# A change to a kernel

A Trainium2 kernel in raw Bass. Each change is traced through the code before it is run; then its result is given, and at the end why.

## The inputs

From the reference program:

~~~python
kernel_name = 'mk_adj_ffn_d1_adj_r2_6ab273'
~~~

The reference program's inputs, by name, type and shape:

~~~text
x: float32 [1354, 256]
adj: float32 [1354, 1354]
L0_gnn_Wq: float32 [256, 256]
L0_gnn_bq: float32 [256]
L0_gnn_Wk: float32 [256, 256]
L0_gnn_bk: float32 [256]
L0_gnn_Wv: float32 [256, 256]
L0_gnn_bv: float32 [256]
L0_ffn_router_w: float32 [256, 8]
L0_ffn_w1: float32 [8, 256, 1024]
L0_ffn_b1: float32 [8, 1024]
L0_ffn_w2: float32 [8, 1024, 256]
L0_ffn_b2: float32 [8, 256]
L0_ffn_gamma: float32 [8, 256]
L0_ffn_beta: float32 [8, 256]
~~~

## The kernel

This version passes the check below. Parts that the changes do not touch are left out, as marked.

~~~python
from contextlib import ExitStack
import numpy as np
import concourse.bass as bass
from concourse import mybir
F32 = mybir.dt.float32
I32 = mybir.dt.int32
F32R = mybir.dt.float32r
BF16 = mybir.dt.bfloat16
ALU = mybir.AluOpType
ACT = mybir.ActivationFunctionType
AX = mybir.AxisListType
P = 128
BANK = 512
LN_EPS = 1e-5
EXPERT_EPS = 1e-6
LEAST = -3.0e38
def block_kernel(nc, x, adj, wqT, wkT, wvT, bias_cols, bv, router_w, w1, b1, w2, norm_rows, out):
    N, D = x.shape
    E, _, F = w1.shape
    K = 2
    T = (N + P - 1) // P
    TAIL = N - (T - 1) * P
    NP = T * P
    DC = D // P
    FC = F // P
    HB = F // BANK
    SLOT_TILES = (K * N + E * (P - 1)) // P
    TK = T * K
    PARTS = 3
    TELL = SLOT_TILES + SLOT_TILES % 2
    HALVES = [(0, T // 2), (T // 2, T)]
    KEY_BANKS = [(b, min(BANK, N - b)) for b in range(0, N, BANK)]
    CHUNKS_PER_BANK = BANK // P
    QK_SCALE = float(D) ** -0.5 / 2
    xf_dram = nc.dram_tensor("xf_rows", (N, D), F32, kind="Internal").ap()
    sum_dram = nc.dram_tensor("sum_rows", (N + P, D), F32, kind="Internal").ap()
    with ExitStack() as ctx:
        arena_at = -(-nc.sbuf_base // 32) * 32
        ctx.enter_context(nc.sbuf_tensor("arena", [P, (nc.sbuf_usable_end - arena_at) // 64 * 64 // 4], F32))
        end = [arena_at]
        start_of = {}
        def place(name, shape, dt=F32, over=None):
            size = -(-int(np.prod(shape[1:])) * (2 if dt == BF16 else 4) // 32) * 32
            if over is None:
                at = end[0]
                end[0] += size
                assert end[0] <= nc.sbuf_usable_end, (name, end[0] - nc.sbuf_usable_end)
            else:
                base, skip = over if isinstance(over, tuple) else (over, 0)
                at = start_of[base] + skip
            start_of[name] = at
            start_of[name + " end"] = at + size
            return nc.alloc_sbuf_tensor_at(name, list(shape), dt, offset=at)
        def chain(base, things):
            made, last = [], base
            for name, shape, dt in things:
                made.append(place(name, shape, dt, over=last))
                last = name + " end"
            return made
        def sem(name):
            return ctx.enter_context(nc.semaphore(name))
        psum = ctx.enter_context(nc.psum_tensor("psum", [P, 8, BANK], F32))
        w1_sb = place("w1_sb", [P, E, DC, F])
        w2_sb = place("w2_sb", [P, E, FC, D])
        x_res = place("x_res", [P, T, D])
# ... lines 66 to 68 left out
        adj_sb = place("adj_sb", [P, 2, N])
        prob = place("prob", [P, N])
        pT_hi = place("pT_hi", [P, T, P], F32R)
# ... lines 72 to 77 left out
        LATE = E // 2
# ... lines 79 to 83 left out
        assert start_of["xnT end"] <= start_of["prob end"]
        b1_rows, before, ones, member = chain("wqkv", [
            ("b1_rows", [E, F], F32),
            ("before", [P, P], BF16),
            ("ones", [P, P], BF16), ("member", [P, T, E], BF16)])
        assert start_of["member end"] <= start_of["wqkv end"]
        b1_tiles = place("b1_tiles", [P, SLOT_TILES, FC], over="bv_rows")
        assert start_of["b1_tiles end"] <= start_of["bv_rows end"]
        stats = place("stats", [P, 6])
        moments = place("moments", [P, 2])
# ... lines 94 to 117 left out
        lower = place("lower", [P, E, E])
        tile_expert_i = place("tile_expert_i", [P, SLOT_TILES], I32)
        expert_hot = place("expert_hot", [E, SLOT_TILES])
        slot_row = place("slot_row", [P, SLOT_TILES], I32)
        slot_token = place("slot_token", [P, SLOT_TILES], I32)
        slot_gate = place("slot_gate", [P, SLOT_TILES])
        row_now = place("row_now", [P, 1], I32)
        token_now = place("token_now", [P, 1], I32)
        (row_hot, blk_hot, hot, best, rest, is_best, where_best, slot_base, slot_pick, slot_f, slot_i, slot_low_i,
         slot_blk_i, slot_low, slot_blk, tile_cmp, tiles_of, start_cmp, block_start, expert_cmp, tile_expert,
         blk_is, slot_tmp, gate_tmp, gates, gate_hi, gate_lo) = chain("qT", [
            ("row_hot", [P, TK, P], F32R),
            ("blk_hot", [P, TK, PARTS, TELL], F32R),
            ("hot", [P, T, K, E], F32), ("best", [P, T, K], F32), ("rest", [P, T, E], F32),
            ("is_best", [P, T, E], F32), ("where_best", [P, T], F32), ("slot_base", [P, T, E], F32),
            ("slot_pick", [P, TK, E], F32), ("slot_f", [P, TK], F32), ("slot_i", [P, TK], I32),
            ("slot_low_i", [P, TK], I32), ("slot_blk_i", [P, TK], I32), ("slot_low", [P, TK], F32),
            ("slot_blk", [P, TK], F32), ("tile_cmp", [P, E, T], F32), ("tiles_of", [P, E], F32),
            ("start_cmp", [P, E, E], F32), ("block_start", [P, E], F32),
            ("expert_cmp", [P, SLOT_TILES, E - 1], F32), ("tile_expert", [P, SLOT_TILES], F32),
            ("blk_is", [P, TK, TELL], F32), ("slot_tmp", [P, SLOT_TILES], F32),
            ("gate_tmp", [P, 3, T], F32), ("gates", [P, T, K], F32), ("gate_hi", [P, TK], F32R),
            ("gate_lo", [P, TK], F32)])
        assert start_of["gate_lo end"] <= start_of["v_hi end"]
        NORM_RING = XB_RING = 4
        norm_sb, w1_hi_odd, w1_lo_odd, hT_sb, xb_slot, y_out = chain("x_res", [
            ("norm_sb", [P, NORM_RING, 3, D], F32),
            ("w1_hi_odd", [P, DC, F], F32R), ("w1_lo_odd", [P, DC, F], F32R), ("hT_sb", [P, 2, FC, P], F32),
            ("xb_slot", [P, XB_RING, D], F32), ("y_out", [P, D], F32)])
        assert start_of["y_out end"] <= start_of["adj_sb"]
        w1_hi_even, w1_lo_even, x_slot, xT_hi, xT_lo, y_sum, y_mid = chain("adj_sb", [
            ("w1_hi_even", [P, DC, F], F32R), ("w1_lo_even", [P, DC, F], F32R), ("x_slot", [P, D], F32),
            ("xT_hi", [P, DC, P], F32R), ("xT_lo", [P, DC, P], F32R), ("y_sum", [P, D], F32), ("y_mid", [P, D], F32)])
        assert start_of["y_mid end"] <= start_of["pT_hi end"]
        w1_hi, w1_lo = (w1_hi_even, w1_hi_odd), (w1_lo_even, w1_lo_odd)
        x0_loaded = sem("x0_loaded")
        x_loaded = sem("x_loaded")
        w_loaded = sem("w_loaded")
        small_loaded = sem("small_loaded")
        adj_loaded = [sem("adj_loaded_even"), sem("adj_loaded_odd")]
        b1_loaded = sem("b1_loaded")
        expert_loaded = sem("expert_loaded")
        late_loaded = sem("late_loaded")
        xf_stored = sem("xf_stored")
        x1_stored = sem("x1_stored")
        norm_loaded = sem("norm_loaded")
        x_gathered = sem("x_gathered")
        sum_added = sem("sum_added")
        out_stored = sem("out_stored")
        pad_zeroed = sem("pad_zeroed")
        iotas = sem("iotas")
        consts = sem("consts")
        routing_consts = sem("routing_consts")
# ... lines 171 to 194 left out
        xfT_done = sem("xfT_done")
        xfT_ready = sem("xfT_ready")
        logits_done = sem("logits_done")
        logit_ready = sem("logit_ready")
        gap_ready = sem("gap_ready")
        gap_exp = sem("gap_exp")
        member_ready = sem("member_ready")
        rank_done = sem("rank_done")
        hot_ready = sem("hot_ready")
        expert_hot_ready = sem("expert_hot_ready")
        experts_ready = sem("experts_ready")
        b1_done = sem("b1_done")
        b1_ready = sem("b1_ready")
        slots_done = sem("slots_done")
        slots_ready = sem("slots_ready")
        token_ready = sem("token_ready")
        xb_ready = sem("xb_ready")
        xT_done = sem("xT_done")
        xT_hi_ready = sem("xT_hi_ready")
        xT_ready = sem("xT_ready")
        w1_hi_ready = sem("w1_hi_ready")
        w1_ready = sem("w1_ready")
        h_done = sem("h_done")
        hT_ready = sem("hT_ready")
        z_done = sem("z_done")
        z_read = sem("z_read")
        y_moments = sem("y_moments")
        y_rstd = sem("y_rstd")
        y_ready = sem("y_ready")
        index_ready = sem("index_ready")
        dve_setup = sem("dve_setup")
        moment_step = sem("moment_step")
        softmax_step = sem("softmax_step")
        finish_step = sem("finish_step")
        route_step = sem("route_step")
        y_step = sem("y_step")
        pool_step = sem("pool_step")
        block = ctx.enter_context(nc.Block())
        PT_PARTS = []
# ... lines 234 to 238 left out
        PT_BANKS = len(PT_PARTS)
        def turned(bank, at, a, b, rows):
            return psum[0:rows, 3 + bank, at:at + (b - a) * P]
        def chunks(tensor, a, b, rows):
            return tensor[0:rows, a:b, :].rearrange("p j n -> p (j n)")
        def row(a):
            return a.rearrange("p a d -> p (a d)")
        @block.sync
        def _(sp):
            sp.dma_start(x_res[:, 0, :], x[0:P, :]).then_inc(x0_loaded, 16)
            sp.dma_start(wqkv[:, 1], wkT.rearrange("(c p) o -> p c o", p=P)).then_inc(w_loaded, 16)
            sp.dma_start(wqkv[:, 2], wvT.rearrange("(c p) o -> p c o", p=P)).then_inc(w_loaded, 16)
            sp.dma_start(wqkv[:, 0], wqT.rearrange("(c p) o -> p c o", p=P)).then_inc(w_loaded, 16)
            sp.dma_start(x_res[:, 1:T - 1, :], x[P:(T - 1) * P, :].rearrange("(t p) d -> p t d", p=P))\
                .then_inc(x_loaded, 16)
            sp.wait_ge(pad_zeroed, 1)
            sp.dma_start(x_res[0:TAIL, T - 1, :], x[(T - 1) * P:N, :]).then_inc(x_loaded, 16)
            sp.dma_start(bias_qk[:], bias_cols).then_inc(small_loaded, 16)
            sp.dma_start(bv_rows[:, :], bv.rearrange("(a d) -> a d", a=1).broadcast_to((P, D)))\
                .then_inc(small_loaded, 16)
            sp.dma_start(router[:, :, :], router_w.rearrange("(c p) e -> p c e", p=P)).then_inc(small_loaded, 16)
            for u in range(2):
                sp.dma_start(adj_sb[:, u, :], adj[u * P:(u + 1) * P, :]).then_inc(adj_loaded[u], 16)
            with sp.Fori(0, E) as e:
                sp.dma_start(w1_sb[:, bass.ds(e, 1)], w1[bass.ds(e, 1)].rearrange("a (c p) f -> p a c f", p=P))\
                    .then_inc(expert_loaded, 16)
            sp.wait_ge(q_done, T)
            sp.dma_start(b1_rows[:], b1).then_inc(b1_loaded, 16)
            def load_w2(e, loaded):
                sp.dma_start(w2_sb[:, bass.ds(e, 1)], w2[bass.ds(e, 1)].rearrange("a (c p) d -> p a c d", p=P))\
                    .then_inc(loaded, 16)
            def store_tile(t, rows):
                sp.wait_ge(x1_ready, t + 1)
                sp.dma_start(sum_dram[bass.ds(t * P, rows), :], row(x_res[0:rows, bass.ds(t, 1), :]))\
                    .then_inc(x1_stored, 16)
                sp.wait_ge(xf_ready, t + 1)
                sp.dma_start(xf_dram[bass.ds(t * P, rows), :], xf_now[0:rows, :]).then_inc(xf_stored, 16)
            def load_adj(t, u, rows):
                sp.wait_ge(p_ready, t - 1)
                sp.dma_start(adj_sb[0:rows, u, :], adj[bass.ds(t * P, rows), :]).then_inc(adj_loaded[u], 16)
            assert 2 * LATE == E == T - 3
            with sp.Fori(0, LATE) as j:
# ... lines 281 to 285 left out
            load_adj(T - 1, (T - 1) % 2, TAIL)
            sp.dma_start(sum_dram[N:N + P, :], x_res[:, 0, :]).then_inc(x1_stored, 16)
            for t in range(E, T - 1):
                store_tile(t, P)
# ... lines 290 to 292 left out
            store_tile(T - 1, TAIL)
            sp.wait_ge(sum_added, 16 * SLOT_TILES)
            sp.dma_start(out, sum_dram[0:N, :]).then_inc(out_stored, 16)
            sp.wait_ge(out_stored, 16)
        @block.tensor
        def _(pe):
            pe.wait_ge(consts, 1)
            def turn_xn(t):
                pe.wait_ge(xn_ready, t + 1)
                for c in range(DC):
                    m = pe.transpose(psum[:, 0, c * P:(c + 1) * P], xn[:, c * P:(c + 1) * P], ident[:])
                m.then_inc(xnT_done, 1)
            def project(t, u):
                pe.wait_ge(xnT_ready, t + 1)
                for w, bank, done in ((1, 1 + u, kv_done), (0, 3 + u, q_done)):
                    if w == 1:
                        for c in range(DC):
                            pe.matmul(psum[:, bank, D:2 * D], xnT[:, u, c, :], wqkv[:, 2, c, :],
                                      start=(c == 0), stop=(c == DC - 1))
                    for o in range(DC):
                        for c in range(DC):
                            m = pe.matmul(psum[:, bank, o * P:(o + 1) * P], wqkv[:, w, c, o * P:(o + 1) * P],
                                          xnT[:, u, c, :], start=(c == 0), stop=(c == DC - 1))
                    m.then_inc(done, 1)
# ... lines 317 to 333 left out
            def scores(t):
                pe.wait_ge(q_ready, t + 1)
                for b, (k0, kn) in enumerate(KEY_BANKS):
                    for c in range(DC):
                        for j, (q, k) in enumerate(((q_hi, k_hi), (q_hi, k_lo), (q_lo, k_hi))):
                            m = pe.matmul(psum[:, b, 0:kn], q[:, c, :], k[:, c, k0:k0 + kn],
                                          start=(c == 0 and j == 0), stop=(c == DC - 1 and j == 2))
                m.then_inc(s_done, 1)
            def turn_probs(t):
                pe.wait_ge(p_ready, t + 1)
                for j in range(T):
                    rows = min(P, N - j * P)
                    a = j % CHUNKS_PER_BANK * P
                    m = pe.transpose(psum[0:rows, 3 + j // CHUNKS_PER_BANK, a:a + P],
                                     prob[:, j * P:j * P + rows], ident[:])
                m.then_inc(pT_done, 1)
            def weigh(p, v, first, last):
                for j in range(T):
                    rows = min(P, N - j * P)
                    m = pe.matmul(psum[:, 6, 0:D], p[0:rows, j, :], v[0:rows, j, :],
                                  start=(first and j == 0), stop=(last and j == T - 1))
                return m
            def weigh_high(t):
                pe.wait_ge(pT_hi_ready, PT_BANKS * t + PT_BANKS)
                weigh(pT_hi, v_hi, True, False)
                weigh(pT_hi, v_lo, False, False)
            def weigh_low(t):
                pe.wait_ge(pT_lo_ready, t + 1)
                weigh(pT_lo, v_hi, False, True).then_inc(pv_done, 1)
            def turn_xf(t):
                pe.wait_ge(xf_ready, t + 1)
                for c in range(DC):
                    m = pe.transpose(psum[:, 7, c * P:(c + 1) * P], xf_now[:, c * P:(c + 1) * P], ident[:])
                m.then_inc(xfT_done, 1)
            def logits(t):
                pe.wait_ge(xfT_ready, t + 1)
                for c in range(DC):
                    m = pe.matmul(psum[:, 7, D:D + E], xfT[:, c, :], router[:, c, :],
                                  start=(c == 0), stop=(c == DC - 1))
                m.then_inc(logits_done, 1)
# ... lines 374 to 385 left out
            weigh_low(1)
            with pe.Fori(2, T - 1) as t:
                turn_probs(t)
                scores(t + 1)
# ... lines 390 to 405 left out
            members = member[:].rearrange("p t e -> p (t e)")
            pe.matmul(psum[:, 0, 0:flat], before[:], members, start=True, stop=False)
            for d in range(1, T):
                pe.matmul(psum[:, 0, d * E:flat], ones[:], members[:, 0:flat - d * E], start=False, stop=(d == T - 1))
            for t in range(T):
                rows = TAIL if t == T - 1 else P
                m = pe.matmul(psum[:, 0, flat:flat + E], ones[0:rows, :], member[0:rows, t, :],
                              start=(t == 0), stop=(t == T - 1))
            m.then_inc(rank_done, 1)
            for h, (t0, t1) in enumerate(HALVES):
                pe.wait_ge(hot_ready, h + 1)
                for a in range(t0 * K, t1 * K):
# ... lines 418 to 423 left out
            pe.wait_ge(b1_loaded, 16)
            for c in range(FC):
                m = pe.matmul(psum[:, 2, c * SLOT_TILES:(c + 1) * SLOT_TILES], b1_rows[:, c * P:(c + 1) * P],
                              expert_hot[:], start=True, stop=True)
            m.then_inc(b1_done, 1)
            def turn_x(i):
                pe.wait_ge(x_gathered, 16 * i + 16)
                for c in range(DC):
                    m = pe.transpose(psum[:, 5, c * P:(c + 1) * P], x_slot[:, c * P:(c + 1) * P], ident[:])
                m.then_inc(xT_done, 1)
            def expert_of(i):
                return pe.value_load(tile_expert_i[0:1, bass.ds(i, 1)], min_val=0, max_val=E - 1)
            def layer1(i, u):
                pe.wait_ge(xT_ready, i + 1)
                pe.wait_ge(w1_ready, i + 1)
                for b in range(HB):
                    for f in range(CHUNKS_PER_BANK):
                        at = (b * CHUNKS_PER_BANK + f) * P
                        for c in range(DC):
                            for j, (w, xt) in enumerate(((w1_hi, xT_hi), (w1_hi, xT_lo), (w1_lo, xT_hi))):
                                m = pe.matmul(psum[:, 2 * u + b, f * P:(f + 1) * P], w[u][:, c, at:at + P],
                                              xt[:, c, :], start=(c == 0 and j == 0), stop=(c == DC - 1 and j == 2))
                    m.then_inc(h_done, 1)
            def layer2(i, u):
                e = expert_of(i)
                pe.wait_ge(hT_ready, i + 1)
                for c in range(FC):
                    m = pe.matmul(psum[:, 4, 0:D], hT_sb[:, u, c, :], w2_sb[:, bass.ds(e, 1), c, :],
                                  start=(c == 0), stop=(c == FC - 1))
                m.then_inc(z_done, 1)
            pe.wait_ge(slots_ready, 2)
            turn_x(0)
            layer1(0, 0)
            turn_x(1)
            pe.wait_ge(b1_ready, 1)
            layer1(1, 1)
            turn_x(2)
            pe.wait_ge(expert_loaded, 16 * (E + LATE))
            pe.wait_ge(late_loaded, 16 * (E - LATE))
            layer2(0, 0)
            with pe.Fori(2, SLOT_TILES - 2, 2) as i:
                for u in range(2):
                    layer1(i + u, u)
                    turn_x(i + u + 1)
                    pe.wait_ge(z_read, i + u - 1)
                    layer2(i + u - 1, 1 - u)
            last = SLOT_TILES - 1
            layer1(last, 0)
            pe.wait_ge(z_read, last - 1)
            layer2(last - 1, 1)
            pe.wait_ge(z_read, last)
            layer2(last, 0)
        @block.vector
        def _(dve):
            def hold():
                dve.memset(held_dve[:], 0.0)
            dve.memset(x_res[64:P, T - 1, :], 0.0).then_inc(pad_zeroed, 1)
            dve.memset(minus_half[:], -0.5).then_inc(dve_setup, 1)
            dve.wait_ge(iotas, 1)
            dve.tensor_scalar(ident[:], col[:], part[:, 0:1], None, ALU.is_equal).then_inc(consts, 1)
            def find_moments(t):
                dve.bn_stats(stats[:], row(x_res[:, bass.ds(t, 1), :])).then_inc(moment_step, 1)
                dve.wait_ge(moment_step, 2 * t + 1)
                hold()
                dve.bn_aggr(moments[:], stats[:]).then_inc(moment_step, 1)
                dve.wait_ge(moment_step, 2 * t + 2)
                dve.tensor_scalar(mean[:, bass.ds(t, 1)], moments[:, 0:1], 1.0, None, ALU.mult)
                dve.tensor_scalar(var_eps[:, bass.ds(t, 1)], moments[:, 1:2], LN_EPS, None, ALU.add)\
                    .then_inc(moments_ready, 1)
            def normalise(t):
                dve.wait_ge(rstd_ready, t + 1)
                dve.tensor_scalar(xn[:], row(x_res[:, bass.ds(t, 1), :]), mean[:, bass.ds(t, 1)],
                                  rstd[:, bass.ds(t, 1)], ALU.subtract, ALU.mult).then_inc(xn_ready, 1)
            def take_qkv(t):
                kv = psum[:, bass.ds(1 + t % 2, 1), :]
                q = psum[:, bass.ds(3 + t % 2, 1), :]
                dve.wait_ge(kv_hi_ready, t + 1)
                for o in range(DC):
                    at = bass.ds(t * P, P)
                    dve.scalar_tensor_tensor(k_lo[:, o, at], row(kv[:, :, o * P:(o + 1) * P]), bias_qk[:, 1, o:o + 1],
                                             k_hi[:, o, at].bitcast(F32), ALU.add, ALU.subtract)
# ... lines 505 to 532 left out
            def take_q(t):
                dve.wait_ge(q_hi_ready, t + 1)
                dve.scalar_tensor_tensor(q_lo[:], qT[:, :, bass.ds(t * P, P)], 1.0, q_hi[:].bitcast(F32),
                                         ALU.mult, ALU.subtract).then_inc(q_ready, 1)
            def take_scores(t, u):
                dve.wait_ge(adj_loaded[u], 8 * (t - u) + 16)
                dve.wait_ge(s_done, t + 1)
                hold()
                dve.tensor_tensor_reduce(adj_sb[:, u, :], psum[:, 0:len(KEY_BANKS), :]
                                         .rearrange("p b n -> p (b n)")[:, 0:N], adj_sb[:, u, :], 2.0, LEAST,
                                         ALU.add, ALU.max, row_max[:]).then_inc(softmax_step, 1)
                dve.wait_ge(softmax_step, t + 1)
                dve.tensor_scalar(neg_max[:], row_max[:], -1.0, None, ALU.mult).then_inc(max_ready, 1)
            def take_probs(t):
                for b, parts in enumerate(PT_PARTS):
                    dve.wait_ge(pT_hi_ready, PT_BANKS * t + b + 1)
                    for bank, at, c0, c1, rows in parts:
                        m = dve.tensor_tensor(chunks(pT_lo, c0, c1, rows), turned(bank, at, c0, c1, rows),
                                              chunks(pT_hi, c0, c1, rows).bitcast(F32), ALU.subtract)
                m.then_inc(pT_lo_ready, 1)
                dve.reciprocal(row_inv[:], row_sum[:]).then_inc(inv_ready, 1)
            def take_logit(t):
                dve.wait_ge(logits_done, t + 1)
                dve.tensor_scalar(logit[:, bass.ds(t, 1), :], psum[:, 7:8, D:D + E], 1.0, None, ALU.mult)\
                    .then_inc(logit_ready, 1)
            def add_attention(t):
# ... lines 559 to 564 left out
                hold()
                dve.bn_stats(stats2[:], xt).then_inc(finish_step, 1)
                dve.wait_ge(finish_step, 2 * t + 1)
                hold()
                dve.bn_aggr(moments2[:], stats2[:]).then_inc(finish_step, 1)
                dve.wait_ge(finish_step, 2 * t + 2)
                dve.tensor_scalar(var2[:], moments2[:, 1:2], LN_EPS, None, ALU.add).then_inc(moments2_ready, 1)
            def norm_x(t, first=False):
                if not first:
                    dve.wait_ge(xfT_done, t)
                    dve.wait_ge(xf_stored, 16 * t)
                dve.wait_ge(rstd2_ready, t + 1)
                dve.tensor_scalar(xf_now[:], row(x_res[:, bass.ds(t, 1), :]), moments2[:, 0:1], rstd2[:, 0:1],
                                  ALU.subtract, ALU.mult).then_inc(xf_ready, 1)
            def attend(t, u, first=False):
                add_attention(t - 1)
                take_probs(t)
                norm_x(t - 1, first)
                take_scores(t + 1, 1 - u)
# ... lines 584 to 611 left out
            def link(ins):
                steps[0] += 1
                ins.then_inc(route_step, 1)
                dve.wait_ge(route_step, steps[0])
            def per_expert(a):
                return a.unsqueeze(2).broadcast_to((P, T, E))
# ... lines 618 to 630 left out
            dve.tensor_tensor(member[:], hot[:, :, 0, :], hot[:, :, 1, :], ALU.add).then_inc(member_ready, 1)
            dve.tensor_tensor(gate_tmp[:, 0], best[:, :, 1], best[:, :, 0], ALU.subtract).then_inc(gap_ready, 1)
            dve.wait_ge(gap_exp, 1)
            link(dve.tensor_scalar(gate_tmp[:, 2], gate_tmp[:, 1], 1.0, None, ALU.add))
            link(dve.reciprocal(gates[:, :, 0], gate_tmp[:, 2]))
            link(dve.tensor_tensor(gates[:, :, 1], gate_tmp[:, 1], gates[:, :, 0], ALU.mult))
            gate_flat = gates[:].rearrange("p t k -> p (t k)")
            link(dve.tensor_copy(gate_hi[:], gate_flat))
            dve.tensor_tensor(gate_lo[:], gate_flat, gate_hi[:].bitcast(F32), ALU.subtract)
            dve.wait_ge(rank_done, 1)
            counts = psum[:, 0, T * E:T * E + E].unsqueeze(2).broadcast_to((P, E, T))
            link(dve.tensor_tensor(tile_cmp[:], counts, tile_edges[:].unsqueeze(1).broadcast_to((P, E, T)), ALU.is_gt))
            link(dve.tensor_reduce(tiles_of[:], tile_cmp[:], AX.X, ALU.add))
            link(dve.tensor_tensor(start_cmp[:], lower[:], tiles_of[:].unsqueeze(1).broadcast_to((P, E, E)), ALU.mult))
            link(dve.tensor_reduce(block_start[:], start_cmp[:], AX.X, ALU.add))
            link(dve.scalar_tensor_tensor(slot_base[:], block_start[:].unsqueeze(1).broadcast_to((P, T, E)), float(P),
                                          psum[:, 0, 0:T * E].rearrange("p (t e) -> p t e", e=E),
                                          ALU.mult, ALU.add))
            for k in range(K):
                m = dve.tensor_tensor(slot_pick[:].rearrange("p (t k) e -> p t k e", k=K)[:, :, k, :],
                                      hot[:, :, k, :], slot_base[:], ALU.mult)
            link(m)
            link(dve.tensor_reduce(slot_f[:], slot_pick[:], AX.X, ALU.add))
# ... lines 654 to 658 left out
            for t0, t1 in HALVES:
# ... lines 660 to 663 left out
                for k in range(K):
                    dve.tensor_tensor(blk_hot[:].rearrange("p (t k) c s -> p t k c s", k=K)[:, t0:t1, k, 0],
                                      blk_is[:].rearrange("p (t k) s -> p t k s", k=K)[:, t0:t1, k],
                                      token_no[:, t0:t1].unsqueeze(2).broadcast_to((P, t1 - t0, TELL)), ALU.mult)
                dve.tensor_tensor(blk_hot[:, a0:a1, 1], blk_is[:, a0:a1],
                                  gate_hi[:, a0:a1].bitcast(F32).unsqueeze(2).broadcast_to(shape), ALU.mult)
                dve.tensor_tensor(blk_hot[:, a0:a1, 2], blk_is[:, a0:a1],
                                  gate_lo[:, a0:a1].unsqueeze(2).broadcast_to(shape), ALU.mult)
                dve.tensor_tensor(row_hot[:, a0:a1], col[:].unsqueeze(1).broadcast_to((P, a1 - a0, P)),
                                  slot_low[:, a0:a1].unsqueeze(2).broadcast_to((P, a1 - a0, P)), ALU.is_equal)\
                    .then_inc(hot_ready, 1)
            link(dve.tensor_tensor(expert_cmp[:], tile_no[:, 0:SLOT_TILES].unsqueeze(2)
                                   .broadcast_to((P, SLOT_TILES, E - 1)),
                                   block_start[:, 1:E].unsqueeze(1).broadcast_to((P, SLOT_TILES, E - 1)),
                                   ALU.is_ge))
            link(dve.tensor_reduce(tile_expert[:], expert_cmp[:], AX.X, ALU.add))
            dve.tensor_scalar(expert_hot[:], tile_expert[0:E, :], part[0:E, 0:1], None, ALU.is_equal)\
                .then_inc(expert_hot_ready, 1)
            dve.tensor_copy(tile_expert_i[:], tile_expert[:]).then_inc(experts_ready, 1)
            dve.wait_ge(slots_done, 1)
            found = psum[:, 1, 0:SLOT_TILES]
            dve.tensor_scalar(slot_token[:], found, -1.0, 0.0, ALU.add, ALU.max).then_inc(slots_ready, 1)
            link(dve.tensor_scalar(slot_tmp[:], found, 0.0, spare[:, 0:1], ALU.is_equal, ALU.mult))
            dve.scalar_tensor_tensor(slot_row[:], found, -1.0, slot_tmp[:], ALU.add, ALU.max)
            dve.tensor_reduce(slot_gate[:], psum[:, 1, TELL:3 * TELL].rearrange("p (c s) -> p s c", c=2)
                              [:, 0:SLOT_TILES, :], AX.X, ALU.add).then_inc(slots_ready, 1)
            def split_w1(i, u, c):
                if c == 0:
                    dve.wait_ge(w1_hi_ready, i + 1)
                e = dve.value_load(tile_expert_i[0:1, bass.ds(i, 1)], min_val=0, max_val=E - 1)
                m = dve.scalar_tensor_tensor(w1_lo[u][:, c, :], row(w1_sb[:, bass.ds(e, 1), c, :]), 1.0,
                                             w1_hi[u][:, c, :].bitcast(F32), ALU.mult, ALU.subtract)
                if c == DC - 1:
                    m.then_inc(w1_ready, 1)
            def take_xT(i):
                dve.wait_ge(xT_hi_ready, i + 1)
                dve.tensor_tensor(xT_lo[:].rearrange("p c n -> p (c n)"), psum[:, 5, 0:D],
                                  xT_hi[:].rearrange("p c n -> p (c n)").bitcast(F32), ALU.subtract)\
                    .then_inc(xT_ready, 1)
            def norm_of(i):
                return norm_sb[:, bass.ds(i % NORM_RING, 1)]
            def find_y_moments(i):
                dve.wait_ge(xb_ready, i + 1)
                dve.wait_ge(z_done, i + 1)
                dve.tensor_tensor(y_sum[:], psum[:, 4, 0:D], row(xb_slot[:, bass.ds(i % XB_RING, 1), :]), ALU.add)\
                    .then_inc(z_read, 1)
                dve.wait_ge(z_read, i + 1)
                dve.bn_stats(stats2[:], y_sum[:]).then_inc(y_step, 1)
                dve.wait_ge(y_step, 4 * i + 1)
                hold()
                dve.bn_aggr(moments2[:], stats2[:]).then_inc(y_step, 1)
                dve.wait_ge(y_step, 4 * i + 2)
                dve.tensor_scalar(var2[:], moments2[:, 1:2], EXPERT_EPS, None, ALU.add).then_inc(y_moments, 1)
                dve.scalar_tensor_tensor(y_mid[:], y_sum[:], moments2[:, 0:1],
                                         norm_of(i)[:, :, 1, :].rearrange("p a d -> p (a d)"),
                                         ALU.subtract, ALU.mult).then_inc(y_step, 1)
            def finish_y(i):
                dve.wait_ge(y_step, 4 * i + 3)
                dve.wait_ge(y_rstd, i + 1)
                dve.scalar_tensor_tensor(y_mid[:], y_mid[:], rstd2[:, 0:1],
                                         norm_of(i)[:, :, 2, :].rearrange("p a d -> p (a d)"),
                                         ALU.mult, ALU.add).then_inc(y_step, 1)
                dve.wait_ge(y_step, 4 * i + 4)
                dve.tensor_scalar(y_out[:], y_mid[:], slot_gate[:, bass.ds(i, 1)], None, ALU.mult)\
                    .then_inc(y_ready, 1)
            def step(i, u, first=False):
                find_y_moments(i - 2)
                split_w1(i + 1, 1 - u, 0)
                if not first:
                    dve.wait_ge(sum_added, 16 * i - 32)
                finish_y(i - 2)
                take_xT(i + 1)
                split_w1(i + 1, 1 - u, 1)
            assert DC == 2 and SLOT_TILES % 2 == 1
            dve.wait_ge(expert_loaded, 16 * (E + LATE))
            split_w1(0, 0, 0)
            split_w1(0, 0, 1)
            take_xT(0)
            dve.wait_ge(b1_done, 1)
            dve.tensor_copy(b1_tiles[:].rearrange("p i c -> p c i"),
                            psum[:, 2, 0:FC * SLOT_TILES].rearrange("p (c i) -> p c i", c=FC)).then_inc(b1_ready, 1)
            split_w1(1, 1, 0)
            split_w1(1, 1, 1)
            take_xT(1)
            dve.wait_ge(h_done, HB)
            split_w1(2, 0, 0)
            split_w1(2, 0, 1)
            take_xT(2)
            step(2, 0, first=True)
            step(3, 1)
            with dve.Fori(4, SLOT_TILES - 2, 2) as i:
                step(i, 0)
                step(i + 1, 1)
            last = SLOT_TILES - 1
            for i in (last - 1, last):
                if i == last - 1:
                    find_y_moments(i - 1)
                    dve.wait_ge(sum_added, 16 * (i - 1))
                    finish_y(i - 1)
                find_y_moments(i)
                dve.wait_ge(sum_added, 16 * i)
                finish_y(i)
        @block.scalar
        def _(act):
            def take_xnT(t, u):
                act.wait_ge(xnT_done, t + 1)
                act.activation(xnT[:, u].rearrange("p c n -> p (c n)"), psum[:, 0, 0:D], ACT.Copy)\
                    .then_inc(xnT_ready, 1)
            def take_kv(t, u):
                act.wait_ge(kv_done, t + 1)
                act.activation(v_hi[:, bass.ds(t, 1), :], psum[:, 1 + u:2 + u, D:2 * D], ACT.Copy)
                for o in range(DC):
                    m = act.activation(k_hi[:, o, bass.ds(t * P, P)], psum[:, 1 + u, o * P:(o + 1) * P],
                                       ACT.Identity, bias=bias_qk[:, 1, o:o + 1])
                m.then_inc(kv_hi_ready, 1)
            take_xnT(0, 0)
            take_xnT(1, 1)
            act.wait_ge(small_loaded, 48)
            with act.Fori(0, T - 4, 2) as i:
                for u in range(2):
                    take_kv(i + u, u)
# ... lines 785 to 791 left out
            def take_q(t):
                act.activation(q_hi[:], qT[:, :, bass.ds(t * P, P)], ACT.Copy).then_inc(q_hi_ready, 1)
            def exponentials(t, u):
                act.wait_ge(max_ready, t + 1)
                act.activation(prob[:], adj_sb[:, u, :], ACT.Exp, bias=neg_max[:, 0:1], accum_out=row_sum[:, 0:1])\
                    .then_inc(p_ready, 1)
            def take_probs(t):
                act.wait_ge(pT_done, t + 1)
                for parts in PT_PARTS:
                    for bank, at, c0, c1, rows in parts:
                        m = act.activation(chunks(pT_hi, c0, c1, rows), turned(bank, at, c0, c1, rows), ACT.Copy)
                    m.then_inc(pT_hi_ready, 1)
            def take_xfT(t):
                act.wait_ge(xfT_done, t + 1)
                act.activation(xfT[:].rearrange("p c n -> p (c n)"), psum[:, 7, 0:D], ACT.Copy)\
                    .then_inc(xfT_ready, 1)
            def attend(t, u, next_q=True):
                take_probs(t)
                if next_q:
                    act.wait_ge(s_done, t + 2)
                    take_q(t + 2)
                take_xfT(t - 1)
                act.wait_ge(inv_ready, t + 1)
                exponentials(t + 1, 1 - u)
# ... lines 816 to 824 left out
            exponentials(1, 1)
            with act.Fori(1, T - 3, 2) as i:
                attend(i, 1)
                attend(i + 1, 0)
            attend(T - 2, 1, next_q=False)
            take_probs(T - 1)
            take_xfT(T - 2)
            take_xfT(T - 1)
            act.wait_ge(gap_ready, 1)
            act.activation(gate_tmp[:, 1], gate_tmp[:, 0], ACT.Exp).then_inc(gap_exp, 1)
            act.wait_ge(experts_ready, 1)
            act.wait_ge(pv_done, T)
            act.wait_ge(expert_loaded, 16 * (E + LATE))
            def expert_of(i):
                return act.value_load(tile_expert_i[0:1, bass.ds(i, 1)], min_val=0, max_val=E - 1)
            def load_norm(i, e):
                act.dma_start(norm_sb[:, bass.ds(i % NORM_RING, 1)],
                              norm_rows[bass.ds(e, 1)].broadcast_to((P, 3, D))
                              .rearrange("p (r a) d -> p r a d", r=1)).then_inc(norm_loaded, 16)
            def split_w1(i, u):
                e = expert_of(i)
                act.activation(w1_hi[u][:], w1_sb[:, bass.ds(e, 1)].rearrange("p e c f -> p (e c) f"), ACT.Copy)\
                    .then_inc(w1_hi_ready, 1)
            def take_xT(i):
                act.wait_ge(xT_done, i + 1)
                act.activation(xT_hi[:].rearrange("p c n -> p (c n)"), psum[:, 5, 0:D], ACT.Copy)\
                    .then_inc(xT_hi_ready, 1)
            def take_h(i, u, b):
                act.wait_ge(h_done, i * HB + b + 1)
                bias = row(b1_tiles[:, bass.ds(i, 1), :])
                for f in range(CHUNKS_PER_BANK):
                    c = b * CHUNKS_PER_BANK + f
                    m = act.activation(hT_sb[:, u, c, :], psum[:, 2 * u + b, f * P:(f + 1) * P],
                                       ACT.Relu, bias=bias[:, c:c + 1])
                return m
            def step(i, u, load=True, first=False, last=False):
                if not last:
                    split_w1(i + 1, 1 - u)
                if not first:
                    act.wait_ge(z_done, i - 1)
                take_h(i, u, 0)
                if not last:
                    take_xT(i + 1)
                take_h(i, u, 1).then_inc(hT_ready, 1)
                if load:
                    e = expert_of(i + 2)
                    act.wait_ge(norm_loaded, 16 * i + 32)
                    if not first:
                        act.wait_ge(y_ready, i - 1)
                    load_norm(i + 2, e)
            assert HB == 2 and NORM_RING == 4
            split_w1(0, 0)
            act.wait_ge(slots_ready, 2)
            act.wait_ge(x1_stored, 16 * (T + 1))
            load_norm(0, expert_of(0))
            take_xT(0)
            act.wait_ge(norm_loaded, 16)
            load_norm(1, expert_of(1))
            act.wait_ge(b1_ready, 1)
            step(0, 0, first=True)
            step(1, 1, first=True)
            with act.Fori(2, SLOT_TILES - 4, 2) as i:
                step(i, 0)
                step(i + 1, 1)
            step(SLOT_TILES - 3, 0)
            step(SLOT_TILES - 2, 1, load=False)
            step(SLOT_TILES - 1, 0, load=False, last=True)
        @block.gpsimd
        def _(pool):
            def hold():
                pool.tensor_tensor(held_pool[:], minus_half[:, 0:1], minus_half[:, 0:1], ALU.mult)
            def iota(tensor, pattern, base, per_partition):
                return pool.iota(tensor[:], pattern, base=base, channel_multiplier=per_partition,
                                 allow_small_or_imprecise_dtypes=True)
            iota(col, [[1, P]], 0, 0)
            iota(part, [[1, 1]], 0, 1).then_inc(iotas, 1)
            pool.wait_ge(dve_setup, 1)
            with pool.Fori(0, T) as t:
                pool.wait_ge(moments_ready, t + 1)
                pool.tensor_tensor(rstd[:, bass.ds(t, 1)], var_eps[:, bass.ds(t, 1)], minus_half[:, bass.ds(t, 1)],
# ... lines 905 to 913 left out
            pool.wait_ge(small_loaded, 48)
            with pool.Fori(0, T) as t:
                pool.wait_ge(xn_ready, t + 1)
                pool.tensor_tensor(x_res[:, bass.ds(t, 1), :], x_res[:, bass.ds(t, 1), :],
                                   bv_rows[:].unsqueeze(1), ALU.add).then_inc(bv_added, 1)
            def rsqrt(t, ready, done):
                pool.wait_ge(ready, t + 1)
                pool.tensor_tensor(rstd2[:], var2[:], minus_half[:, 0:1], ALU.pow).then_inc(done, 1)
            with pool.Fori(0, T) as t:
                rsqrt(t, moments2_ready, rstd2_ready)
            def gather(i):
                pool.tensor_copy(token_now[:], slot_token[:, bass.ds(i, 1)]).then_inc(token_ready, 1)
                pool.wait_ge(token_ready, i + 1)
                hold()
                pool.indirect_dma_start(x_slot[:], None, xf_dram,
                                        bass.IndirectOffsetOnAxis(ap=token_now[:, 0:1], axis=0))\
                    .then_inc(x_gathered, 16)
            def add_bias(i):
                pool.wait_ge(norm_loaded, 16 * i + 16)
                pool.wait_ge(xT_done, i + 1)
                pool.tensor_tensor(xb_slot[:, bass.ds(i % XB_RING, 1), :], x_slot[:].unsqueeze(1),
                                   norm_sb[:, bass.ds(i % NORM_RING, 1), 0, :], ALU.add).then_inc(xb_ready, 1)
                pool.wait_ge(xb_ready, i + 1)
            def add_rows(i):
                pool.tensor_copy(row_now[:], slot_row[:, bass.ds(i, 1)]).then_inc(index_ready, 1)
                pool.wait_ge(index_ready, i + 1)
                pool.wait_ge(y_ready, i + 1)
                hold()
                pool.indirect_dma_start(sum_dram, bass.IndirectOffsetOnAxis(ap=row_now[:, 0:1], axis=0), y_out[:], None,
                                        compute_op=ALU.add).then_inc(sum_added, 16)
            pool.wait_ge(slots_ready, 1)
            pool.wait_ge(xf_stored, 16 * T)
# ... lines 946 to 955 left out
            with pool.Fori(3, SLOT_TILES - 2) as i:
                rsqrt(i - 2, y_moments, y_rstd)
                add_bias(i + 1)
                gather(i + 2)
                pool.wait_ge(sum_added, 16 * i - 32)
                add_rows(i - 2)
            last = SLOT_TILES - 1
            for i in range(last - 3, SLOT_TILES):
                rsqrt(i, y_moments, y_rstd)
                if i == last - 3:
                    add_bias(last)
                pool.wait_ge(sum_added, 16 * i)
                add_rows(i)
_INS = ["x", "adj", "wqT", "wkT", "wvT", "bias_cols", "bv", "router_w", "w1", "b1", "w2", "norm_rows"]
def kernel(x, adj, L0_gnn_Wq, L0_gnn_bq, L0_gnn_Wk, L0_gnn_bk, L0_gnn_Wv, L0_gnn_bv, L0_ffn_router_w, L0_ffn_w1,
# ... lines 971 to 979 left out
    for name in _INS:
        a = np.ascontiguousarray(given[name])
        arrays[name] = a
        args.append(nc.dram_tensor(name, a.shape, mybir.dt.from_np(a.dtype), kind="ExternalInput").ap())
    out = nc.dram_tensor("out", arrays["x"].shape, F32, kind="ExternalOutput").ap()
# ... lines 985 to 988 left out
~~~

## The check

Each version is built for the chip and then run in the instruction-level simulator with its race detector on. The run must end, and the outputs must be finite and agree with the reference within bounds. A version can fail by a data race, a semaphore race, a deadlock, NaN or inf, wrong values, a read of memory that it has not written, or a refusal by the build. The simulator fills memory that was never written with NaN and refuses most reads of bytes that still belong to an earlier tile. The race detector takes semaphore waits and drains, with what follows from them, as order. Queue order serves between TensorE's matmuls and transposes, except in the row-tile case below; on another engine it does not order a compute instruction's write after an earlier compute instruction's read, whatever the distance. It also counts as data races, when nothing orders them, two engines on one PSUM bank and 32-partition quadrant, reads included; two matmuls from different row tiles of one tiling mode into one bank and quadrant; and two Pool instructions in which different Q7 cores both read or both write the same 16 partitions, the cores being counted from each operand's start partition. A wait on an engine's compute instruction covers its earlier compute instructions. Most reads of SBUF or PSUM bytes last written under another tensor's name are refused, padding included.

## Change 1, to the kernel above

~~~diff
--- before.py
+++ after.py
@@ -140,16 +140,14 @@
             ("gate_lo", [P, TK], F32)])
         assert start_of["gate_lo end"] <= start_of["v_hi end"]
         NORM_RING = XB_RING = 4
-        norm_sb, w1_hi_odd, w1_lo_odd, hT_sb, xb_slot, y_out = chain("x_res", [
+        norm_sb, w1_now, hT_sb, xb_slot, y_out = chain("x_res", [
             ("norm_sb", [P, NORM_RING, 3, D], F32),
-            ("w1_hi_odd", [P, DC, F], F32R), ("w1_lo_odd", [P, DC, F], F32R), ("hT_sb", [P, 2, FC, P], F32),
+            ("w1_now", [P, 2, DC, F], F32), ("hT_sb", [P, 2, FC, P], F32),
             ("xb_slot", [P, XB_RING, D], F32), ("y_out", [P, D], F32)])
         assert start_of["y_out end"] <= start_of["adj_sb"]
-        w1_hi_even, w1_lo_even, x_slot, xT_hi, xT_lo, y_sum, y_mid = chain("adj_sb", [
-            ("w1_hi_even", [P, DC, F], F32R), ("w1_lo_even", [P, DC, F], F32R), ("x_slot", [P, D], F32),
-            ("xT_hi", [P, DC, P], F32R), ("xT_lo", [P, DC, P], F32R), ("y_sum", [P, D], F32), ("y_mid", [P, D], F32)])
-        assert start_of["y_mid end"] <= start_of["pT_hi end"]
-        w1_hi, w1_lo = (w1_hi_even, w1_hi_odd), (w1_lo_even, w1_lo_odd)
+        x_slot, xT_slot, y_sum, y_mid = chain("adj_sb", [
+            ("x_slot", [P, D], F32), ("xT_slot", [P, DC, P], F32), ("y_sum", [P, D], F32), ("y_mid", [P, D], F32)])
+        assert start_of["y_mid end"] <= start_of["adj_sb end"]
         x0_loaded = sem("x0_loaded")
         x_loaded = sem("x_loaded")
         w_loaded = sem("w_loaded")
@@ -210,9 +208,7 @@
         token_ready = sem("token_ready")
         xb_ready = sem("xb_ready")
         xT_done = sem("xT_done")
-        xT_hi_ready = sem("xT_hi_ready")
         xT_ready = sem("xT_ready")
-        w1_hi_ready = sem("w1_hi_ready")
         w1_ready = sem("w1_ready")
         h_done = sem("h_done")
         hT_ready = sem("hT_ready")
@@ -440,9 +436,8 @@
                     for f in range(CHUNKS_PER_BANK):
                         at = (b * CHUNKS_PER_BANK + f) * P
                         for c in range(DC):
-                            for j, (w, xt) in enumerate(((w1_hi, xT_hi), (w1_hi, xT_lo), (w1_lo, xT_hi))):
-                                m = pe.matmul(psum[:, 2 * u + b, f * P:(f + 1) * P], w[u][:, c, at:at + P],
-                                              xt[:, c, :], start=(c == 0 and j == 0), stop=(c == DC - 1 and j == 2))
+                            m = pe.matmul(psum[:, 2 * u + b, f * P:(f + 1) * P], w1_now[:, u, c, at:at + P],
+                                          xT_slot[:, c, :], start=(c == 0), stop=(c == DC - 1))
                     m.then_inc(h_done, 1)
             def layer2(i, u):
                 e = expert_of(i)
@@ -687,19 +682,6 @@
             dve.scalar_tensor_tensor(slot_row[:], found, -1.0, slot_tmp[:], ALU.add, ALU.max)
             dve.tensor_reduce(slot_gate[:], psum[:, 1, TELL:3 * TELL].rearrange("p (c s) -> p s c", c=2)
                               [:, 0:SLOT_TILES, :], AX.X, ALU.add).then_inc(slots_ready, 1)
-            def split_w1(i, u, c):
-                if c == 0:
-                    dve.wait_ge(w1_hi_ready, i + 1)
-                e = dve.value_load(tile_expert_i[0:1, bass.ds(i, 1)], min_val=0, max_val=E - 1)
-                m = dve.scalar_tensor_tensor(w1_lo[u][:, c, :], row(w1_sb[:, bass.ds(e, 1), c, :]), 1.0,
-                                             w1_hi[u][:, c, :].bitcast(F32), ALU.mult, ALU.subtract)
-                if c == DC - 1:
-                    m.then_inc(w1_ready, 1)
-            def take_xT(i):
-                dve.wait_ge(xT_hi_ready, i + 1)
-                dve.tensor_tensor(xT_lo[:].rearrange("p c n -> p (c n)"), psum[:, 5, 0:D],
-                                  xT_hi[:].rearrange("p c n -> p (c n)").bitcast(F32), ALU.subtract)\
-                    .then_inc(xT_ready, 1)
             def norm_of(i):
                 return norm_sb[:, bass.ds(i % NORM_RING, 1)]
             def find_y_moments(i):
@@ -726,40 +708,12 @@
                 dve.wait_ge(y_step, 4 * i + 4)
                 dve.tensor_scalar(y_out[:], y_mid[:], slot_gate[:, bass.ds(i, 1)], None, ALU.mult)\
                     .then_inc(y_ready, 1)
-            def step(i, u, first=False):
-                find_y_moments(i - 2)
-                split_w1(i + 1, 1 - u, 0)
-                if not first:
-                    dve.wait_ge(sum_added, 16 * i - 32)
-                finish_y(i - 2)
-                take_xT(i + 1)
-                split_w1(i + 1, 1 - u, 1)
-            assert DC == 2 and SLOT_TILES % 2 == 1
-            dve.wait_ge(expert_loaded, 16 * (E + LATE))
-            split_w1(0, 0, 0)
-            split_w1(0, 0, 1)
-            take_xT(0)
             dve.wait_ge(b1_done, 1)
             dve.tensor_copy(b1_tiles[:].rearrange("p i c -> p c i"),
                             psum[:, 2, 0:FC * SLOT_TILES].rearrange("p (c i) -> p c i", c=FC)).then_inc(b1_ready, 1)
-            split_w1(1, 1, 0)
-            split_w1(1, 1, 1)
-            take_xT(1)
-            dve.wait_ge(h_done, HB)
-            split_w1(2, 0, 0)
-            split_w1(2, 0, 1)
-            take_xT(2)
-            step(2, 0, first=True)
-            step(3, 1)
-            with dve.Fori(4, SLOT_TILES - 2, 2) as i:
-                step(i, 0)
-                step(i + 1, 1)
-            last = SLOT_TILES - 1
-            for i in (last - 1, last):
-                if i == last - 1:
-                    find_y_moments(i - 1)
-                    dve.wait_ge(sum_added, 16 * (i - 1))
-                    finish_y(i - 1)
+            find_y_moments(0)
+            finish_y(0)
+            with dve.Fori(1, SLOT_TILES) as i:
                 find_y_moments(i)
                 dve.wait_ge(sum_added, 16 * i)
                 finish_y(i)
@@ -841,14 +795,14 @@
                 act.dma_start(norm_sb[:, bass.ds(i % NORM_RING, 1)],
                               norm_rows[bass.ds(e, 1)].broadcast_to((P, 3, D))
                               .rearrange("p (r a) d -> p r a d", r=1)).then_inc(norm_loaded, 16)
-            def split_w1(i, u):
+            def take_w1(i, u):
                 e = expert_of(i)
-                act.activation(w1_hi[u][:], w1_sb[:, bass.ds(e, 1)].rearrange("p e c f -> p (e c) f"), ACT.Copy)\
-                    .then_inc(w1_hi_ready, 1)
+                act.activation(w1_now[:, u], w1_sb[:, bass.ds(e, 1)].rearrange("p e c f -> p (e c) f"), ACT.Copy)\
+                    .then_inc(w1_ready, 1)
             def take_xT(i):
                 act.wait_ge(xT_done, i + 1)
-                act.activation(xT_hi[:].rearrange("p c n -> p (c n)"), psum[:, 5, 0:D], ACT.Copy)\
-                    .then_inc(xT_hi_ready, 1)
+                act.activation(xT_slot[:].rearrange("p c n -> p (c n)"), psum[:, 5, 0:D], ACT.Copy)\
+                    .then_inc(xT_ready, 1)
             def take_h(i, u, b):
                 act.wait_ge(h_done, i * HB + b + 1)
                 bias = row(b1_tiles[:, bass.ds(i, 1), :])
@@ -859,7 +813,7 @@
                 return m
             def step(i, u, load=True, first=False, last=False):
                 if not last:
-                    split_w1(i + 1, 1 - u)
+                    take_w1(i + 1, 1 - u)
                 if not first:
                     act.wait_ge(z_done, i - 1)
                 take_h(i, u, 0)
@@ -872,8 +826,8 @@
                     if not first:
                         act.wait_ge(y_ready, i - 1)
                     load_norm(i + 2, e)
-            assert HB == 2 and NORM_RING == 4
-            split_w1(0, 0)
+            assert HB == 2 and NORM_RING == 4 and SLOT_TILES % 2 == 1
+            take_w1(0, 0)
             act.wait_ge(slots_ready, 2)
             act.wait_ge(x1_stored, 16 * (T + 1))
             load_norm(0, expert_of(0))
~~~

### Trace

**1. The hunks.**
- Chains: `w1_now [P,2,DC,F]` replaces `w1_hi_odd`/`w1_lo_odd` over `x_res`; the even pair leaves `adj_sb`; `x_slot`, `xT_slot`, `y_sum`, `y_mid` start at `adj_sb`.
- Semaphores: `xT_hi_ready` and `w1_hi_ready` removed.
- PE `layer1`: one F32 matmul per chunk instead of three F32R ones; banks 2u+b.
- DVE: `split_w1`, `take_xT`, `step` removed, with waits on `expert_loaded`, `w1_hi_ready`, `xT_hi_ready`, `h_done`; a plain loop 1..SLOT_TILES-1.
- ACT: `take_w1` writes `w1_now[:, u]` and increments `w1_ready`; `take_xT` writes `xT_slot` and increments `xT_ready`; the first call is `take_w1(0, 0)`.

**2. Constants.** DC = 2 gives D = 256, and HB = 2 gives F = 1024. Scores use one bank per 512 keys below bank 3, so T ≤ 12. `2 * LATE == E == T - 3` makes T odd. T = 11, E = 8 fits. An odd SLOT_TILES with 1280 < N ≤ 1408 is 27 or 29. The `w1_sb` and `w2_sb` sizes are 65536 bytes each.

**3. Bytes over `x_res`.** `norm_sb` is 4·3·256·4 = 12288. `w1_now` is 2·2·1024·4 = 16384, equal to the two tensors removed. So `w1_now[:, 0]` is at 12288..20480 from `x_res`, and `w1_now[:, 1]` at 20480..28672. `y_out` still ends at 41984. `x_res` is 11·1024 = 11264, so `w1_now` misses it, and the late `x1_stored` wait does not matter to it. It lies over tensors of the omitted lines 66 to 68.

**4. Bytes over `adj_sb`.** Four KiB are used, against 8N > 10 KiB. Does `gather(0)` overtake an adjacency reader? Pool waits `slots_ready`, DVE got there through `pT_hi_ready` of tile T-1, and PE's `turn_probs` had waited `p_ready`, incremented by the last exponential. Closed. `xT_slot` and `y_sum` start later still.

**5. Loop ordering, trip i = 2.** `take_xT(3)` overwrites `xT_slot` after `take_h(2, 0, 0)`, which proves only bank 0 of `layer1(2)`. But it also waits `xT_done >= 4`, and `turn_x(3)` follows `layer1(2)` on PE; a wait covers earlier instructions. Closed. `take_w1(3, 1)` follows `take_h(1, 1, 1)`, which waited `h_done >= 4`, so `layer1(1)` is finished. `layer1(2)` reuses banks 0 and 1: `xT_ready >= 3` comes from ACT after all of `take_h(0)`. Bank 5: `layer1(2)` waits `xT_ready >= 3` before `turn_x(3)`. `hT_sb[:, 0]` is guarded by `z_done >= 1`.

**6. DVE loop.** i = 0 has no `sum_added` wait; i = 1 waits 16, i = 28 (for 29 tiles) waits 448, as before. `y_sum` is rewritten after `y_step 4i+3` and `4i+4`. `y_mid` is rewritten after `z_read`, whose increment follows the `y_out` instruction. `y_out` itself waits for `sum_added`. `var2` and `rstd2` are ordered by `y_rstd` and `y_moments`. No new cycle: in Pool trip i, `add_bias(i+1)` needs `turn_x(i+1)`, whose `x_gathered` came from trip i-1, and `norm_loaded` needs `y_ready` of i-3, also earlier. `b1_tiles` over `bv_rows`: `norm_x` waited `rstd2_ready`, after Pool's bias loop. Closed.

**7. Operands and values.** F32 weights and moving data match what `layer2` already uses. The copy into `w1_now[:, u]` is [P,2,1024] on both sides. Precision does not fall. `xT_slot` and the half `w1_now[:, u]` that PE reads are written whole under their own names before PE reads them.

**8. Who used bytes 12288..20480 before?** In the old code the first ACT write, `split_w1(0, 0)`, went to `adj_sb`. The first ACT write over the `x_res` chain came only after `slots_ready >= 2` and `b1_ready`. Now `take_w1(0, 0)` is issued after `experts_ready`, `pv_done >= T` and `expert_loaded`, but before `act.wait_ge(slots_ready, 2)`. Are routing tables there?

**9. The routing chain's size.** For 29 tiles: `row_hot` 22·128·4 = 11264; `blk_hot` 22·3·30·4, padded 7936; `hot` through `slot_pick` 2624; six slot vectors 576; `tile_cmp` to `block_start` 672; `expert_cmp` 832; `tile_expert` 128; `blk_is` 2640; `slot_tmp` 128; the gate tensors 448. The sum is 27248 bytes, and the assert requires it to end by the end of `v_hi`. For 27 tiles it is about 26 KB.

**10. Where the chain from `qT` lies.** The placement line is omitted, so the printed constraints must locate it.
- It cannot lie in the reloaded half of `w2_sb`: SP's printed code after `store_tile(T - 1, TAIL)` issues no weight load, so late weights are issued earlier than that.
- It cannot cover the first 8192 bytes of `adj_sb`: the passing code let ACT write `w1_hi_even` there before `slots_ready`.
- It cannot sit wholly after `pT_hi`: 131072 + 11264 + at least 30720 (required before `adj_sb` by the `y_out` assert) + about 16200 for `adj_sb` and `prob` + 5632 + 27248 is about 222000, above the about 208 KiB usable that the Trainium skill's SBUF page gives.

It therefore lies between `x_res` and `adj_sb`. Three lines are omitted there. With one tensor per line of the large kind (T·D·4 = 11264 each), `qT` must be first and `v_hi` last, since two tensors hold only 22528 bytes, less than the chain needs. Then `qT`, hence `row_hot`, begins at 11264 and ends at 22528.

**11. The resulting overlap.** `w1_now[:, 0]` at 12288..20480 falls inside `row_hot`. DVE writes `row_hot` with `.then_inc(hot_ready, 1)`. PE reads the hot tables in the loop after `pe.wait_ge(hot_ready, h + 1)`; the exact matmul is in omitted lines, but `slots_done` follows it and `hot_ready` exists for it. ACT needs `experts_ready`, which DVE increments after building the tables, without waiting for `slots_done`. `dve.wait_ge(slots_done, 1)` comes after that increment. `pv_done >= T` belongs to attention matmuls issued before the routing ones. Nothing orders PE's reads of `row_hot` before ACT's write.

**12. Correction on timing.** PE may well finish first in simulated time, since DVE runs several linked operations between `hot_ready` and `experts_ready`. Values may then be right, but the detector counts only waits and drains as order, so the pair still races. The second slot, `take_w1(1, 1)`, follows `slots_ready >= 2` and is safe.

**13. Weighing.** The steady loop, banks, counts and arithmetic close. The remaining fault is the first weight copy, moved from freed adjacency space onto live routing tables without the `slots_ready` wait. It depends on an inferred layout, though capacity and the asserts point to it strongly. A data race between ACT's write and PE's table reads is expected; a foreign-tensor read is the less likely form.

Verdict before the run: it fails with a data race (chance of passing: 17 in 100).

### Result

The version failed with a data race.

~~~text
RaceCondition: Single-core race (core 0)
WRITE(w1_now_138) without proper synchronization with prior op READ(row_hot_110) which is PE instruction #892, but this WRITE is only synchronized with PE instructions through #880.
Prior Instruction I-734 :  PE Matmult out=[dt.float32@psum_set+512:[[4096, 128], [1, 90]]] in=[dt.float32r@blk_hot_111_set+990:[[1980, 128], [1, 90]], dt.float32r@row_hot_110_set+1408:[[2816, 128], [1, 128]]] start_tensor_calc=False stop_tensor_calc=False tile_size=(128, 128) tile_position=(0, 0) 
Current Instruction I-2091 : ACT Activation out=[dt.float32@w1_now_138_set:[[4096, 128], [1, 2048]]] in=[dt.float32@w1_sb_49_set:R[Activation_tmp_2089][[16384, 128], [1, 2048]], 0, 1, 0] func=ActivationFunctionType.Copy  update:S[w1_ready]++1
~~~

## Trying a fix

Step 11 found this race. The write of `w1_now` is `take_w1(0, 0)`, and PE #892 reads `row_hot`; ACT is synchronized with PE only through #880. The write must follow `slots_done`, which `slots_ready` carries, so moving it below the existing wait suffices.

~~~diff
--- before.py
+++ after.py
@@ -828,6 +828,6 @@
                     load_norm(i + 2, e)
             assert HB == 2 and NORM_RING == 4 and SLOT_TILES % 2 == 1
+            act.wait_ge(slots_ready, 2)
             take_w1(0, 0)
-            act.wait_ge(slots_ready, 2)
             act.wait_ge(x1_stored, 16 * (T + 1))
             load_norm(0, expert_of(0))
~~~

DVE increments `slots_ready` only after `slots_done`, and its second increment also follows its last table reads, so `slots_ready >= 2` orders PE and DVE table accesses before the copy. No new cycle arises: PE and DVE reach those increments without `w1_ready`. The copy stays ahead of its reader `layer1(0, 0)`, and no count or byte total changes. The remaining risk is a second fault in the shortened DVE loop or over left-out tensors, which the first race hid. Chance of passing: 88 in 100.

The patched version passed the check.

The run confirms that one existing ACT wait, moved ahead of the copy, satisfies the detector; the patched version was not run on a chip. The patch cures the fault. It gives up only the overlap of the first weight copy with the slot matmuls and the last routing steps. The later copies already follow `slots_ready`, so no other printed place needs the same mend. The run does not show that the value 2 is needed, since the first increment already follows `slots_done`.

## Why change 1 failed

The deciding rule, from the check, is that a write by ACT needs an order made of waits or drains, with what follows from them, after every earlier read of its bytes; `experts_ready` and `pv_done` give none over the slot matmuls. Before the change the same early copy went to `w1_hi_even` over `adj_sb`, away from the routing tables.

A chip would be exposed too: the Trainium skill's architecture overview calls unsynced concurrent access by independent engines a real hazard. An early copy could spoil the slot tables; this was not run.

The trace in hindsight. Steps 8 to 11 decided it, with the true cause. The address in step 10 rested on omitted placement lines and was a guess; the message confirms the overlap, T = 11 (2816 / 128 = 22) and 29 slot tiles (`[1, 90]` is 3 · 30), not the exact start.

Step 9 is false twice: "`blk_is` 2640" pads to 2656, and "The sum is 27248 bytes" should be 27264. Step 10 reuses 27248; its comparison with about 208 KiB comes out the same with 27264.

Step 8's "only after `slots_ready >= 2` and `b1_ready`" holds for ACT's own instructions, not for the DMAs that ACT issues: `load_norm(0, expert_of(0))`, into `norm_sb`, precedes `act.wait_ge(b1_ready, 1)`.

Step 12's guess that PE finishes first is not settled. The patched version supports steps 5 to 7 on the new loop, counts and values in the simulator.

To carry over. When a buffer moves to another overlay base, take its first write and list the waits and drains before it, then check that they cover the last reads and writes of every tensor formerly at those bytes, on every engine and by every DMA. A wait on the producer of sibling results, here `experts_ready`, does not cover a consumer that the producer has not yet waited for.
